# A change to a kernel

A Trainium2 kernel in raw Bass. Each change is traced through the code before it is run; then its result is given, and at the end why.

## The inputs

The reference program's inputs, by name, type and shape:

~~~text
x: float32 [1250, 1024]
src: int32 [21250]
dst: int32 [21250]
edge_type_8: int32 [21250]
edge_weight: float32 [21250]
L0_gnn_wenc: float32 [500, 1024]
L0_gnn_benc: float32 [500]
L0_gnn_wdec: float32 [1024, 500]
L0_gnn_bdec: float32 [1024]
L0_gnn_conv_weight: float32 [500, 500]
L0_gnn_lin_weight: float32 [500, 500]
L0_ffn_w1: float32 [4, 1024, 512]
L0_ffn_b1: float32 [4, 512]
L0_ffn_w2: float32 [4, 512, 1024]
L0_ffn_b2: float32 [4, 1024]
L0_ffn_wr: float32 [1024, 4]
L0_ffn_br: float32 [4]
L1_gnn_weight: float32 [8, 1024, 1024]
L1_gnn_root: float32 [1024, 1024]
L1_gnn_bias: float32 [1024]
L1_gnn_w_gate: float32 [2048, 1024]
L1_gnn_b_gate: float32 [1024]
L1_ffn_gate_w: float32 [8, 1024]
L1_ffn_gate_b: float32 [8]
L1_ffn_expert_bias: float32 [8]
L1_ffn_w1: float32 [8, 1024, 512]
L1_ffn_b1: float32 [8, 512]
L1_ffn_w2: float32 [8, 512, 1024]
L1_ffn_b2: float32 [8, 1024]
~~~

## The kernel

This version passes the check below. Parts that the changes do not touch are left out, as marked.

~~~python
from contextlib import ExitStack
import concourse.bass as bass
import numpy as np
from concourse import mybir
F32 = mybir.dt.float32
F32R = mybir.dt.float32r
BF16 = mybir.dt.bfloat16
I32 = mybir.dt.int32
U32 = mybir.dt.uint32
ALU = mybir.AluOpType
ACT = mybir.ActivationFunctionType
AX = mybir.AxisListType
P = 128
N_NODES = 1250
D = 1024
NT = -(-N_NODES // P)
NPAD = NT * P
# ... lines 18 to 21 left out
EMBP = 512
EMBC = EMBP - 8
KE = EMBP // P
N_EDGES = 21250
ET = -(-N_EDGES // P)
RING = 8
RING0 = 16
BATCH = 4
SCATTERED = 100
# ... lines 31 to 36 stand in the diff
def slot_steps(j, m):
    if j == 0 and m < BARE:
        return ()
    if m == 0:
        return 5, 7
    if j < 2:
# ... lines 43 to 47 left out
assert SLOTS % RING == 0 and slots_before(3, NT) + END == SLOTS
# ... lines 49 to 63 left out
TOKG = [(0, 512), (512, 512), (1024, 256)]
# ... lines 65 to 104 left out
HT = NT // 2
# ... lines 106 to 121 left out
def build(nc, a, out):
    ctx = ExitStack()
    with ctx:
# ... lines 125 to 149 left out
        def place(name, region, shape, dt=F32, skip=0):
            return nc.alloc_sbuf_tensor_at(name, shape, dt, offset=at[region] + 4 * skip)
        X = place("X", "x", [P, NT, D])
        XT = place("XT", "xt", [P, KD, NPAD])
        U = place("U", "u", [P, NT * D])
        W = place("W", "w", [P, 2, 8 * HALF])
        room = place("room", "room", [P, 4, D])
        rows_h2 = XT[:].rearrange("p k n -> p (k n)")[:, 0:RING0 * EMBP].rearrange("p (b n) -> p b n", n=EMBP)
# ... lines 158 to 182 left out
        t3 = place("t3", "xn", [P, HT, HALF])
        u2 = place("u2", "xn", [P, HT, HALF], skip=HT * HALF)
        c21 = [place(f"c21_{b}", r, [P, HALF], skip=n) for b, (r, n) in enumerate((("hot", 0), ("hot", HALF), ("lists", 0)))]
        s1h, s1l, s2h, s2l = (place(f"s{x}", "x", [P, HT, KE, P], F32R, skip=i * HT * HALF) for i, x in enumerate(("1h", "1l", "2h", "2l")))
        s1_raw, s2_raw = (place(f"s{x}_raw", "x", [P, HT, KE, P], skip=i * HT * HALF) for x, i in ((1, 1), (2, 3)))
        stage = [place(f"stage{b}", r, [P, 4, KE, P], F32R) for b, r in enumerate(("b2", "xn"))]
        stage_raw = [place(f"stage_raw{b}", r, [P, 4, KE, P]) for b, r in enumerate(("b2", "xn"))]
        score_rows = place("score_rows", "os", [8, NPAD])
        agg_h = place("agg_h", "xn", [P, 2, KE, P], F32R)
        agg_l = place("agg_l", "xn", [P, 2, KE, P], F32R, skip=D)
# ... lines 193 to 195 left out
        score_ring = place("score_ring", "hot", [8, 2, P])
        xT4 = place("xT4", "os", [P, 2, KD, P])
        gate_h = [place(f"gate_h{h}", r, [P, 8, HALF], F32R) for h, r in enumerate(("xt", "u"))]
        gate_l = [place(f"gate_l{h}", r, [P, 8, HALF], F32R, skip=8 * HALF) for h, r in enumerate(("xt", "u"))]
        gate_raw = [place(f"gate_raw{h}", r, [P, 8, HALF], skip=8 * HALF) for h, r in enumerate(("xt", "u"))]
        unit_raw = place("unit_raw", "w", [P, 8, HALF], skip=8 * HALF)
        y_at = [("room", i * D) for i in range(4)] + [("xn", D), ("xn", 0), ("os", 0)]
# ... lines 203 to 207 left out
        hot01 = place("hot01", "hot", [P, HOTS, P], F32R)
        gate0_half = place("gate0_half", "hot", [P, HALF], skip=HOTS * P)
# ... lines 210 to 216 left out
        agg = U[:, KE * NPAD:].rearrange("p (m n) -> p m n", m=NT)
# ... lines 218 to 245 left out
        before = sb("before", [P, P])
# ... lines 247 to 251 left out
        l_w = place("l_w", "lists", [P, SLOTS], skip=1 * SLOTS)
        l_src = place("l_src", "lists", [P, SLOTS], I32, skip=2 * SLOTS)
        l_row8 = sb("l_row8", [P, SLOTS], I32)
        l_rel = place("l_rel", "lists", [P, SLOTS], skip=3 * SLOTS)
        l_row = sb("l_row", [P, SLOTS])
        l_tile = sb("l_tile", [P, SLOTS], I32)
        l_inv_at = place("l_inv_at", "lists", [P, SLOTS], I32, skip=4 * SLOTS)
        l_inv = sb("l_inv", [P, SLOTS])
        l_tmp = place("l_tmp", "lists", [P, SLOTS], skip=5 * SLOTS)
# ... lines 261 to 266 stand in the diff
        pre = sb("pre", [P, 8, NT])
        prei = sb("prei", [P, 2, NT], I32)
        stats = sb("stats", [P, 2, 2, 6])
        mv = sb("mv", [P, NT, 2])
        std = sb("std", [P, NT])
        rstd = sb("rstd", [P, NT])
# ... lines 273 to 283 left out
        pair_lane_oh = place("pair_lane_oh", "xn", [P, PT, P], F32R)
        pair_val = place("pair_val", "xn", [P, PT, 2, ESLOTS], F32R, skip=PT * P)
        pair_scratch = [0]
        def pairs_of(name, n, dt=F32):
            skip = PT * P + 2 * PT * ESLOTS + pair_scratch[0]
            pair_scratch[0] += -(-n // 8) * 8
            return place(name, "xn", [P, n], dt, skip=skip)
# ... lines 291 to 296 left out
        pair_hot, pair_cum = (pairs_of(f"pair_{x}", E0 * PT) for x in ("hot", "cum"))
# ... lines 298 to 327 left out
        tok_rows = [place(f"tok_rows{i}", r, [P, D], skip=n) for i, (r, n) in enumerate((("u", 0), ("u", D), ("b2", 0), ("hot", 0)))]
# ... lines 329 to 335 left out
        tok_w1h, tok_w1l = (place(f"tok_w1{x}", "xt", [P, KD, HID], F32R, skip=i * 8 * HALF) for i, x in enumerate("hl"))
        tok_w2h, tok_w2l = (place(f"tok_w2{x}", "w", [P, 2 * KH, HALF], F32R, skip=i * 8 * HALF) for i, x in enumerate("hl"))
        tok_raw1 = [place("tok_raw1_0", "room", [P, KD, HID]), place("tok_raw1_1", "x", [P, KD, HID])]
        tok_raw2 = [[place(f"tok_raw2_0{h}", "x", [P, KH, HALF], skip=(8 + 4 * h) * HALF) for h in range(2)],
                    [place("tok_raw2_10", "xt", [P, KH, HALF], skip=16 * HALF), place("tok_raw2_11", "xn", [P, KH, HALF])]]
        tok_out = [place(f"tok_out{b}", "os", [P, D], skip=2 * b * HALF) for b in range(2)]
        tok_x = [place(f"tok_x{b}", "x", [P, D], skip=(16 + 2 * b) * HALF) for b in range(2)]
        pairs = [ctx.enter_context(nc.psum_tensor(f"pair{i}", [P, D], F32)) for i in range(4)]
        banks = [pairs[i // 2][:, (i % 2) * HALF:(i % 2 + 1) * HALF] for i in range(8)]
        a_bank, v_bank, t_bank = banks[0:2], banks[2:4], banks[4:6]
        sum_bank = [banks[2], banks[3], banks[6], banks[7]]
# ... lines 347 to 367 left out
        (rows_in,) = sems(RING0, "rows_in")
# ... lines 369 to 372 left out
        high_ready, low_ready, row_off_ready, hot01_ready = sem("high_ready"), sem("low_ready"), sem("row_off_ready"), sem("hot01_ready")
# ... lines 374 to 387 left out
        hot_ready, slot_added = sem("hot_ready"), sem("slot_added")
        slot_summed = sem("slot_summed")
# ... lines 390 to 474 left out
        def _(sp):
            for dst, src in ((e_dst, a["dst"]), (e_src, a["src"]), (e_typ, a["edge_type_8"]), (e_w, a["edge_weight"])):
                sp.dma_start(dst, src.rearrange("(p t) -> p t", t=ET)).then_inc(edges_in, 16)
            tiles = a["x"][0:(NT - 1) * P, :].rearrange("(m p) d -> p m d", p=P)
            for i in range(2):
                lo, hi = (0, 4) if i == 0 else (4, NT - 1)
                sp.dma_start(X[:, lo:hi, :], tiles[:, lo:hi, :]).then_inc(x_in[i], 16)
# ... lines 482 to 517 left out
            sp.wait_ge(slot_summed, RING0 + SLOTS)
# ... lines 519 to 642 left out
            for m in range(NT):
                if m == 2:
                    sp.wait_ge(slot_summed, RING0 + 2 * SLOTS)
# ... lines 646 to 655 left out
            def weights(new, loads, arrived):
                sp.sem_inc(sp_turn, 1)
# ... lines 658 to 660 left out
                with sp.Else():
                    sp.sem_inc(arrived, 16 * len(loads))
# ... lines 663 to 671 left out
            def load_b1(e, b):
                sp.dma_start(tok_b1[:, b, :], a["L1_ffn_b1"][bass.ds(e, 1), :].rearrange("e n -> (e n)").partition_broadcast(P)).then_inc(tok_b1_in[b], 16)
            def load_b2(e, b):
                sp.dma_start(tok_b2[:, b, :], a["L1_ffn_b2"][bass.ds(e, 1), :].rearrange("e n -> (e n)").partition_broadcast(P)).then_inc(tok_b2_in[b], 16)
# ... lines 676 to 705 left out
        def _(pool):
# ... lines 707 to 730 left out
            for s in range(SLOTS):
                if s >= RING0:
                    pool.wait_ge(slot_summed, s + 1)
                pool.indirect_dma_start(rows_h2[:, s % RING0, :], None, h2_dram,
                                        bass.IndirectOffsetOnAxis(ap=l_src[:, s:s + 1], axis=0)
                                        ).then_inc(rows_in[s % RING0], 16)
# ... lines 737 to 759 left out
            with pool.Fori(0, SLOTS // RING) as i:
                pool.tensor_copy(at_ring[:, 0, :], l_inv_at[:, bass.ds(RING * i, RING)]).then_inc(at_ready, 1)
                pool.wait_ge(at_ready, i + 1)
                pool.sem_inc(issued, 1)
# ... lines 764 to 767 left out
                pool.wait_ge(inv_in, 16 * RING * (i + 1))
                pool.sem_inc(issued, 1)
                pool.tensor_copy(l_inv[:, bass.ds(RING * i, RING)], inv_ring[:, :]).then_inc(inv_kept, 1)
                pool.wait_ge(inv_kept, i + 1)
                pool.sem_inc(issued, 1)
            pool.sem_inc(inv_listed, 1)
# ... lines 774 to 782 left out
            for s in range(SLOTS):
                if s >= RING1:
                    pool.wait_ge(slot_summed, RING0 + SLOTS + s - RING1 + 1)
# ... lines 786 to 804 left out
            pool.sem_inc(tok_out_free, 2)
            for s in range(TSLOTS):
# ... lines 807 to 815 left out
                if s >= 2:
                    pool.wait_ge(out_done[s % 2], 16 * (s // 2))
                    pool.sem_inc(tok_out_free, 1)
# ... lines 819 to 823 left out
        def _(pe):
            mm = nc.tensor.matmul
            pe.sem_inc(slot_summed, RING0)
# ... lines 827 to 841 left out
            def transpose_x1(tiles):
                for m in tiles:
# ... lines 844 to 858 left out
            for g, (lo, n) in enumerate(TOKG):
                pe.wait_ge(t_read, T_LN1 + 2 * min(NT, (lo + n) // P))
                for c in range(KE):
# ... lines 862 to 864 left out
                    for k in range(KD):
                        last = mm(a_bank[q % 2][:, 0:n], w[:, k, c * P:(c + 1) * P], XT[:, k, lo:lo + n],
# ... lines 867 to 876 left out
            def from_h(base, k0, tiles=range(NT), between=lambda: None):
                for m in tiles:
# ... lines 879 to 885 left out
                        between()
            from_h(A_H2, 0, between=next_column)
            assert next(column, None) is None
            for s in range(SLOTS):
                if s in LIN_AT:
                    from_h(A_LIN, KE, [LIN_AT.index(s)])
# ... lines 892 to 903 stand in the diff
                pe.wait_ge(t_read, T_AGG + m + 1)
                for h in range(2):
                    q = V_DEC + 2 * m + h
                    pe.wait_ge(v_read, q - 1)
                    o = v_bank[q % 2]
                    for k in range(KE):
# ... lines 910 to 923 left out
            def route(g):
                lo, cnt = TOKG[g]
                pe.wait_ge(exp_xT_ready, 2 * ((lo + cnt) // P))
                pe.wait_ge(a_read, A_ROUTE + g - 1)
                for k in range(KD):
                    last = mm(a_bank[(A_ROUTE + g) % 2][0:E0, 0:cnt], w_route[:, k, :], XT[:, k, lo:lo + cnt],
# ... lines 930 to 968 left out
            def expert_up(s):
                pe.reg_load([exp_regs[s % 2]], exp_at[0:1, s:s + 1])
                at = exp_index[s % 2] = pe.snap(exp_regs[s % 2], min_val=0, max_val=E0 - 1)
# ... lines 972 to 976 left out
                for k in range(KD):
                    last = mm(up_bank[0][:], exp_xT[:, k, :], exp_w[:, bass.ds(at, 1), 0, k, :].rearrange("p o n -> p (o n)"),
# ... lines 979 to 1085 left out
                                last.then_inc(w_free, 1)
                        last.then_inc(a_full, 1)
            def sum_slot(s):
                p = s // 2
                if s % 2 == 0 and p >= 3:
                    pe.wait_ge(slot_added, SLOTS + p - 2)
# ... lines 1092 to 1098 stand in the diff
                    mm(o[:, cols], hot_s, high[:, cols], start=first, stop=False)
                for h in range(2):
                    cols = slice(h * HALF, (h + 1) * HALF)
                    done = mm(o[:, cols], hot_s, low[:, cols], start=False, stop=last)
                done.then_inc(slot_summed, 1)
            for j in range(4):
# ... lines 1105 to 1237 left out
        def _(act):
            def copy(dst, src, func=ACT.Copy, **kw):
                return nc.scalar.activation(dst, src, func, **kw)
# ... lines 1241 to 1243 left out
            def tile_scaled(row, m, base):
                act.wait_ge(rstd_tile_ready, base + m + 1)
                nc.scalar.activation(row, X[:, m, :], ACT.Identity, scale=rstd[:, m:m + 1], bias=nmr[:, m:m + 1]).then_inc(xn_ready, 1)
# ... lines 1247 to 1253 left out
            def take_x1(m):
                for j in range(2):
                    n = T_LN1 + 2 * m + j
                    act.wait_ge(t_full, n + 1)
                    copy(XT[:, 4 * j:4 * j + 4, m * P:(m + 1) * P],
# ... lines 1259 to 1274 left out
            for g, (lo, n) in enumerate(TOKG):
                for c in range(KE):
                    q = A_ENC + g * KE + c
                    act.wait_ge(a_full, q + 1)
                    nc.scalar.activation(hT[:, c, lo:lo + n], a_bank[q % 2][:, 0:n], ACT.Sigmoid,
# ... lines 1280 to 1283 left out
                            norm1(m + 2)
            for m in range(NT):
                q, k = A_H2 + m, m % 4
                act.wait_ge(a_full, q + 1)
                if m >= 4:
                    act.wait_ge(os_out[k], 16 * (m // 4))
# ... lines 1290 to 1299 stand in the diff
                if s == BIAS_AT + 8:
                    act.wait_ge(bg_t_full, 1)
                    copy(bg_rows[:], t_bank[1][0:2 * E0 * KH, 0:P]).then_inc(bg_kept, 1)
                    act.wait_ge(bg_kept, 1)
                    act.dma_start(bg_dram, bg_rows[:]).then_inc(bg_stored, 16)
                if s == DEC_H_AT:
                    act.wait_ge(w_in[0], 32)
                    act.wait_ge(a_full, A_LIN + NT)
# ... lines 1308 to 1313 stand in the diff
            def piece_h(k):
                copy(wh[:, k, :], raw[:, k, :]).then_inc(wh_ready, 1)
            agg_high(0)
            for m in range(NT + 2):
                if m + 1 < NT:
                    agg_high(m + 1)
# ... lines 1320 to 1324 left out
                if m >= 2:
                    for j in range(2):
                        act.wait_ge(exp_x_full, 2 * (m - 2) + j + 1)
                        copy(XT[:, 4 * j:4 * j + 4, (m - 2) * P:(m - 1) * P],
# ... lines 1329 to 1331 left out
            def expert_xT(s):
                for j in range(2):
                    act.wait_ge(exp_x_full, 2 * NT + 2 * s + j + 1)
                    copy(exp_xT[:, 4 * j:4 * j + 4, :], tx_bank[j][:].rearrange("p (q n) -> p q n", q=4)).then_inc(exp_xT_ready, 1)
            expert_xT(0)
            for s in range(ESLOTS):
# ... lines 1338 to 1347 left out
                copy(exp_hT[:], th_bank[:].rearrange("p (q n) -> p q n", q=4)).then_inc(exp_hT_ready, 1)
# ... lines 1349 to 1356 left out
            def keep_y(r, h, m):
# ... lines 1358 to 1362 left out
                copy(OS[:, k, :], a_bank[(A_Y + j) % 2][:]).then_inc(a_read, 1)
                act.wait_ge(a_read, 2 * NT * r + (A_Y + j + 1))
                at = slice(r, r + 1) if isinstance(r, int) else bass.ds(r, 1)
                act.dma_start(y_dram[m * P:(m + 1) * P, at, h * HALF:(h + 1) * HALF],
                              OS[:, k:k + 1, :]).then_inc(os_out[k], 16)
            for m in range(NT + 2):
# ... lines 1369 to 1376 left out
                if m < NT:
                    for j in range(2):
                        n = T_LN3 + 2 * m + j
                        act.wait_ge(t_full, n + 1)
                        copy(xh[:, m, 4 * j:4 * j + 4, :], t_bank[n % 2][:].rearrange("p (q n) -> p q n", q=4)).then_inc(xh_ready, 1)
            def sums_high(i):
                act.wait_ge(s_ready, S_READY + i + 1)
                for raw_s, high in ((s2_raw[:, i], s2h[:, i]), (s1_raw[:, i], s1h[:, i]),
                                    (stage_raw[i % 2][:, 1], stage[i % 2][:, 0]), (stage_raw[i % 2][:, 3], stage[i % 2][:, 2])):
                    copy(high, raw_s).then_inc(sh_ready, 1)
            def quad_h(r, p):
# ... lines 1388 to 1392 left out
                for k in range(KE):
# ... lines 1394 to 1399 left out
                    copy(sq_h[:, k, :], src[:, k, :]).then_inc(wh_ready, 1)
            def root_h(pieces):
                act.wait_ge(raw_in, 48)
                if pieces[0] == 0:
                    act.sem_inc(wh_ready, 8 * SPLIT_ROOT - pieces_at(REL, M1))
# ... lines 1405 to 1430 left out
            for r in range(1, REL):
                for p in range(7):
                    for i in range(HT):
# ... lines 1434 to 1443 left out
                        if p == M1:
# ... lines 1445 to 1450 left out
                            copy(t3[:, i, :], rel_bank(p, i)[:]).then_inc(a_read, 1)
# ... lines 1452 to 1456 left out
            def keep_gate0(n):
# ... lines 1458 to 1460 left out
                copy(gate0_half[:], v_bank[(V_GATE0 + n) % 2][:]).then_inc(gate0_kept, 1)
# ... lines 1462 to 1465 left out
            for s in range(SLOTS):
                if s >= 1:
                    act.wait_ge(hot01_ready, s)
                nc.scalar.activation(row_off[:], iota_free[:, 0:P], ACT.Abs, bias=l_row[:, s:s + 1], scale=-1.0).then_inc(row_off_ready, 1)
                act.wait_ge(*y_here(s))
                if s >= 3:
                    act.wait_ge(slot_summed, RING0 + SLOTS + s - 2)
                copy(high_y[s % 3][:], rows_y[s % RING1][:], scale=l_inv[:, s:s + 1]).then_inc(high_ready, 1)
                act.wait_ge(row_off_ready, s + 1)
                if s >= HOTS:
                    act.wait_ge(slot_summed, RING0 + SLOTS + s - HOTS + 1)
                nc.scalar.activation(hot01[:, s % HOTS, :], row_off[:], ACT.Relu, bias=ones[:, 0:1], scale=-1.0).then_inc(hot01_ready, 1)
                if s in gate0_after:
                    keep_gate0(gate0_after[s])
                if s + 1 in UNIT_END:
                    j = UNIT_END.index(s + 1) + 1
                    for k in range(KD):
# ... lines 1483 to 1486 left out
                        copy(wh[:, k, :], unit_raw[:, k, :]).then_inc(wh_ready, 1)
            for h in range(2):
                for k in range(KD):
                    if k % 4 == 0:
                        act.wait_ge(*gate_here(2 * h + k // 4))
                    copy(gate_h[h][:, k, :], gate_raw[h][:, k, :]).then_inc(gate_h_ready, 1)
# ... lines 1493 to 1499 left out
            def keep_xT4(m):
                if m >= 2:
                    act.wait_ge(route_full, ROUTED + m - 1)
                for j in range(2):
                    act.wait_ge(x4_full, X4 + 2 * m + j + 1)
                    copy(xT4[:, m % 2, 4 * j:4 * j + 4, :], x4_bank[j][:].rearrange("p (q n) -> p q n", q=4)).then_inc(xT4_ready, 1)
            def keep_scores4(m):
# ... lines 1507 to 1509 left out
                copy(score_ring[0:E1, m % 2, :], route_bank[0:E1, 0:P]).then_inc(score_kept, 1)
            for m in range(NT):
                for j in range(2):
# ... lines 1513 to 1516 left out
                    copy(uh[:, m % 2, 4 * j:4 * j + 4, :], t_bank[q % 2][:].rearrange("p (q n) -> p q n", q=4)).then_inc(uh_ready, 1)
# ... lines 1518 to 1537 left out
            def rows_high(s):
                for j in range(2):
                    act.wait_ge(tx_full, 2 * s + (j + 1))
                    copy(tok_xh[:, 4 * j:4 * j + 4, :], tx_bank[j][:].rearrange("p (q n) -> p q n", q=4)).then_inc(tok_xh_ready, 1)
            def hidden_high(s, b):
                act.wait_ge(th_full, s + 1)
                copy(tok_hh[b][:, :, :], th_bank[:].rearrange("p (q n) -> p q n", q=4), ACT.Relu).then_inc(tok_hh_ready, 1)
            def w1_high(b):
                for k in range(KD):
                    copy(tok_w1h[:, k, :], tok_raw1[b][:, k, :]).then_inc(tok_w1h_ready, 1)
            def w2_high(b):
                for k in range(2 * KH):
                    copy(tok_w2h[:, k, :], tok_raw2[b][k // KH][:, k % KH, :]).then_inc(tok_w2h_ready, 1)
            def if_new(new, work, b, ready):
                act.sem_inc(act_turn, 1)
                with act.If(new != 0):
                    work(b)
                with act.Else():
                    act.sem_inc(ready, 8)
# ... lines 1557 to 1590 left out
        def _(dve):
# ... lines 1592 to 1602 left out
            def second_part(low, high, n, ready):
                dve.wait_ge(*ready)
                v.tensor_tensor(low, t_bank[n % 2][:].rearrange("p (q n) -> p q n", q=4), high.bitcast(F32),
                                ALU.subtract).then_inc(t_read, 1)
# ... lines 1607 to 1611 left out
            def tile_scale(m, base):
                dve.wait_ge(std_tile_ready, base + m + 1)
                link(v.reciprocal(rstd[:, m:m + 1], std[:, m:m + 1]))
                v.scalar_tensor_tensor(nmr[:, m:m + 1], mv[:, m, 0:1], -1.0, rstd[:, m:m + 1], ALU.mult, ALU.mult).then_inc(rstd_tile_ready, 1)
            def sort(key, groups, cols, onehot, cum, pos, bank, full, tmp, far, between=lambda: None, rows=P, least=0):
# ... lines 1617 to 1632 left out
                v.tensor_tensor(pre[:, 1, gs], pre[:, 0, gs], pre[:, 2, gs], ALU.subtract).then_inc(counts_ready, 1)
# ... lines 1634 to 1641 left out
                link(v.tensor_tensor(pre[:, 6, gs], pre[:, 5, gs], pre[:, 4, gs], ALU.subtract))
                link(v.scalar_tensor_tensor(pre[:, 7, gs], pre[:, 6, gs], float(P), bank[:, 0:groups], ALU.mult, ALU.add))
                v.sem_inc(v_read, 1)
                link(v.scalar_tensor_tensor(pre[:, 3, gs], pre[:, 7, gs], 1.0, pre[:, 2, gs], ALU.subtract, ALU.subtract))
                if wide:
                    v.scalar_tensor_tensor(tmp, key, float(groups), far, ALU.is_ge, ALU.mult)
                    link(v.tensor_tensor(by_group(cum), by_group(cum), pre[:, 3, gs].unsqueeze(2).broadcast_to(shape), ALU.add))
                    link(v.tensor_tensor(onehot, cum, onehot, ALU.mult))
                else:
                    for g in range(groups):
                        part = slice(g * cols, (g + 1) * cols)
                        last = v.scalar_tensor_tensor(onehot[:, part], cum[:, part], pre[:, 3, g:g + 1], onehot[:, part], ALU.add, ALU.mult)
                    v.scalar_tensor_tensor(tmp, key, float(groups), far, ALU.is_ge, ALU.mult)
# ... lines 1655 to 1662 left out
            v.sem_inc(wl_ready, 1)
# ... lines 1664 to 1669 left out
            v.tensor_scalar(tok_pad[:], tok_id[:], float(N_NODES + 1), 100.0, ALU.is_ge, ALU.mult)
# ... lines 1671 to 1674 left out
            v.tensor_scalar(e_slot, iota_free[:, 0:ET], float(P), NOWHERE, ALU.mult, ALU.add)
# ... lines 1676 to 1684 left out
            slot_groups(l_tile[:], l_tmp[:], SLOTS, NT)
# ... lines 1686 to 1690 left out
            link(v.scalar_tensor_tensor(e_pack, e_src, float(REL), e_typ, ALU.mult, ALU.add))
            link(v.tensor_scalar(e_pos, e_t1, 1.0, float(1 << ROWSHIFT), ALU.add, ALU.mult))
# ... lines 1693 to 1696 left out
            link(v.scalar_tensor_tensor(e_at, e_lane, float(SLOTS), e_slot, ALU.mult, ALU.add))
            v.sem_inc(scatter_ready, 1)
            dve.wait_ge(list_zero, 16)
            def permute(t, k, first=False):
                if not first:
                    dve.wait_ge(perm_done, t - 3)
                col = (lambda ap: ap[:, t:t + 1]) if isinstance(t, int) else (lambda ap: ap[:, bass.ds(t, 1)])
                v.tensor_scalar(perm_lane[:, k, :], perm_iota[:, 0:P], col(e_lane), None, ALU.is_equal)
                v.tensor_scalar(perm_val[:, k, 0:SLOTS], perm_iota, col(e_slot), col(e_pack), ALU.is_equal, ALU.mult)
                v.tensor_scalar(perm_val[:, k, SLOTS:2 * SLOTS], perm_iota, col(e_slot), col(e_w), ALU.is_equal,
                                ALU.mult).then_inc(perm_ready, 1)
# ... lines 1708 to 1711 left out
            v.tensor_tensor(l_w[:], list_bank[:, SLOTS:2 * SLOTS], l_part[:, :, 1], ALU.add)
# ... lines 1713 to 1718 left out
            link(v.tensor_scalar(l_row[:], l_inv_at[:], 1.0, None, ALU.subtract))
            link(v.tensor_scalar(l_tmp[:], l_row[:], 0.0, None, ALU.max))
            link(v.scalar_tensor_tensor(l_tmp[:], l_tile[:], float(P), l_tmp[:], ALU.mult, ALU.add))
            link(v.scalar_tensor_tensor(l_inv_at[:], l_tmp[:], float(REL), l_rel[:], ALU.mult, ALU.add))
            v.sem_inc(list_ready, 1)
            def make_hots(lo):
                col = lambda ap: ap[:, lo:lo + BATCH]
                ks = slice(lo % RING, lo % RING + BATCH)
                def wide(ap, n):
                    return ap.unsqueeze(2).broadcast_to([P, BATCH, n])
                def iota(n):
                    return sum_iota[:, 0:n].unsqueeze(1).broadcast_to([P, BATCH, n])
# ... lines 1731 to 1745 stand in the diff
            for lo in range(0, RING, BATCH):
# ... lines 1747 to 1756 stand in the diff
                    if m == 0:
                        dve.wait_ge(bias_in, 16)
                    link(v.tensor_tensor(X[:, m, :], X[:, m, :], b_dec, ALU.add))
                add_slots(lo)
                if lo + RING < SLOTS:
                    make_hots(lo + RING)
                if lo in range(DEC_L_AT, DEC_L_AT + 16, BATCH):
                    for i in range((lo - DEC_L_AT) // 2, (lo - DEC_L_AT) // 2 + 2):
# ... lines 1765 to 1771 stand in the diff
            def agg_low(m):
                second_part(agg_l[:, m % 2, :, :], agg_h[:, m % 2, :, :], T_AGG + m, (xh_ready, m + 1))
            def keep_route(g):
                lo, cnt = TOKG[g]
                dve.wait_ge(a_full, A_ROUTE + g + 1)
                v.tensor_copy(score_rows[0:E0, lo:lo + cnt], a_bank[(A_ROUTE + g) % 2][0:E0, 0:cnt]).then_inc(a_read, 1)
            agg_low(0)
            for m in range(NT):
# ... lines 1780 to 1787 left out
                if m == NT - 1:
                    link(v.tensor_scalar(X[:, m, :], X[:, m, :], pad_mask[:], None, ALU.mult))
# ... lines 1790 to 1793 left out
            v.tensor_scalar(pair_far[:], iota_free[:, 0:PT], 0.0, NOWHERE, ALU.mult, ALU.add)
            for k in range(TOP0):
                v.tensor_copy(pair_id[:, k * NT:(k + 1) * NT], tok_id[:])
                v.tensor_scalar(pair_k[:, k * NT:(k + 1) * NT], tok_id[:], 0.0, float(k), ALU.mult, ALU.add)
# ... lines 1798 to 1805 left out
            v.sem_inc(v_read, 1)
# ... lines 1807 to 1813 left out
            v.tensor_tensor(gsm[:, 0, :], top[:, :, 1], top[:, :, 0], ALU.subtract).then_inc(gate_exp_in, 1)
# ... lines 1815 to 1817 left out
            def gate_values():
# ... lines 1819 to 1821 left out
                link(v.tensor_tensor(gsm[:, 4, :], gsm[:, 3, :], gsm[:, 1, :], ALU.mult))
# ... lines 1823 to 1833 left out
            v.tensor_tensor(pair_val[:, :, 0, :], pair_in_slot, per_pair(pair_id[:], ESLOTS), ALU.mult)
            v.tensor_tensor(pair_val[:, :, 1, :], pair_in_slot, per_pair(pair_k[:], ESLOTS), ALU.mult)
# ... lines 1836 to 1840 left out
            link(v.tensor_scalar(exp_at[:], pair_sum[:], -1.0, float(E0 - 1), ALU.mult, ALU.add))
            v.sem_inc(exp_of_ready, 1)
            dve.wait_ge(v_full, V_LIST0 + 1)
            listed = v_bank[V_LIST0 % 2][:, 0:ESLOTS]
            v.tensor_scalar(exp_list[:], listed, 1.0, 0.0, ALU.subtract, ALU.max)
            link(v.tensor_scalar(pair_sum[:], listed, 0.0, float(1 << 14), ALU.is_equal, ALU.mult))
            link(v.scalar_tensor_tensor(pair_sum[:], v_bank[V_LIST0 % 2][:, ESLOTS:2 * ESLOTS], 1.0, pair_sum[:], ALU.mult, ALU.add))
            link(v.scalar_tensor_tensor(pair_sum[:], listed, float(TOP0), pair_sum[:], ALU.mult, ALU.add))
            link(v.tensor_scalar(exp_put[:], pair_sum[:], float(TOP0), None, ALU.subtract))
            v.sem_inc(v_read, 1)
            v.sem_inc(exp_list_ready, 1)
            def piece_l(unit, k):
                dve.wait_ge(wh_ready, 8 * unit + (k + 1))
                v.tensor_tensor(wl[:, k, :], raw[:, k, :], wh[:, k, :].bitcast(F32), ALU.subtract).then_inc(wl_ready, 1)
# ... lines 1855 to 1882 left out
            for s in range(ESLOTS):
# ... lines 1884 to 1887 left out
                v.tensor_tensor(exp_h[:], exp_h[:], exp_bg[:, 1, :], ALU.subtract).then_inc(exp_hm_ready, 1)
# ... lines 1889 to 1911 left out
            def sums(i, steps):
                def part(x, m, c):
                    return x[:, m, KE * c:KE * (c + 1), :].bitcast(F32)
                lo, hi = i, HT + i
# ... lines 1916 to 1922 left out
                if 1 in steps:
# ... lines 1924 to 1928 left out
                    v.tensor_tensor(s4, s4, part(xl, lo, 1), ALU.add).then_inc(s_ready, 1)
            def sums_low(i):
                dve.wait_ge(s_ready, S_READY + i + 1)
                for n, (raw_s, high, low) in enumerate((
# ... lines 1933 to 1936 left out
                    last = v.tensor_tensor(low, raw_s, high.bitcast(F32), ALU.subtract)
                last.then_inc(sl_ready, 1)
            def quad_l(r, p):
                src = {M1: quad11, M2: quad21, M6: quad11, M7: quad12, M4: quad21, M5: quad11, M3: quad22}[p]
                for k in range(KE):
# ... lines 1942 to 1947 left out
                    v.tensor_tensor(sq_l[:, k, :], src[:, k, :], sq_h[:, k, :].bitcast(F32), ALU.subtract).then_inc(wl_ready, 1)
# ... lines 1949 to 1967 left out
            for r in range(1, REL):
                for p in range(7):
                    if p == M2:
                        for q in (12, 22):
                            dve.wait_ge(*quad_here(q, r))
                        combine(quad12, quad22, quad12, ALU.subtract)
# ... lines 1974 to 1976 left out
                    if p == M6:
                        combine(quad21, quad21, quad11, ALU.subtract)
                        dve.wait_ge(combined, combined_at(r) + 3)
                        combine(quad11, quad22, quad11, ALU.subtract)
                        dve.wait_ge(combined, combined_at(r) + 4)
                    for i in range(HT):
                        if i == HT - 1:
# ... lines 1984 to 1987 left out
                            else:
                                v.sem_inc(wl_ready, 8 * SPLIT_ROOT - pieces_at(REL, M1))
                                for k in range(KD):
# ... lines 1991 to 1996 left out
                                    v.tensor_tensor(wl[:, k, :], raw[:, k, :], wh[:, k, :].bitcast(F32), ALU.subtract).then_inc(wl_ready, 1)
# ... lines 1998 to 2017 left out
                            sum_into(t3[:, i, :], r, p, i, t3[:, i, :]).then_inc(sums_read, 1)
                        elif p == M3 and not (r + 1 == REL and i == HT - 1):
                            dve.wait_ge(sums_read, summed_at(r) + 4 * HT + i + 1)
                            sum_into(u2[:, i, :], r, p, i, u2[:, i, :]).then_inc(sums_read, 1)
            pair_regs = [dve.alloc_register(f"pair_tile{k}") for k in range(BATCH)]
            def pair_tiles(lo):
# ... lines 2024 to 2030 stand in the diff
                dve.wait_ge(slot_summed, RING0 + SLOTS + 2 * p + 2)
                dve.wait_ge(slot_added, SLOTS + p)
                dve.wait_ge(v_read, V_ROOT + evicted)
                v.tensor_tensor(u_rows[:, bass.ds(tile, 1), :], sum_pair[p % 3][:].rearrange("p (o n) -> p o n", o=1),
                                u_rows[:, bass.ds(tile, 1), :], ALU.add).then_inc(slot_added, 1)
            def evict(q, added):
                j, m = divmod(q, NT)
# ... lines 2038 to 2040 left out
                dve.wait_ge(slot_added, SLOTS + added)
                v.tensor_tensor(u_rows[:, m, cols], o[:], u_rows[:, m, cols], ALU.add).then_inc(v_read, 1)
            AHEAD = 3
            tiles = {}
            def step(s, evicted):
                if s % BATCH == 2:
                    tiles[0], tiles[1] = pair_tiles(s - 2)
                if s % 2 == 0 and s > 0:
                    add_pair((s - 2) // 2, tiles[((s - 2) // 2) % 2], min(evicted, 2 * NT))
# ... lines 2050 to 2059 left out
            for j in range(4):
# ... lines 2061 to 2066 left out
                for i in range(CHANGE if j < 3 else END):
# ... lines 2068 to 2071 left out
                    if i == CHANGE - AHEAD - 1 and j < 3:
                        for k in range(KD):
                            dve.wait_ge(wh_ready, 8 * (SPLIT_ROOT + j + 1) + (k + 1))
                            v.tensor_tensor(wl[:, k, :], unit_raw[:, k, :], wh[:, k, :].bitcast(F32), ALU.subtract).then_inc(wl_ready, 1)
            add_pair(PAIRS - 1, tiles[1], 2 * NT)
            dve.wait_ge(slot_added, SLOTS + PAIRS)
            v.sem_inc(agg_ready, 1)
            dve.wait_ge(gate0_kept, G_KEPT + 2 * NT)
            v.sem_inc(v_read, 2 * NT)
            def gate_low(k):
                dve.wait_ge(gate_h_ready, k + 1)
                h, k8 = divmod(k, KD)
                v.tensor_tensor(gate_l[h][:, k8, :], gate_raw[h][:, k8, :], gate_h[h][:, k8, :].bitcast(F32), ALU.subtract).then_inc(gate_l_ready, 1)
# ... lines 2085 to 2100 left out
            for m in range(NT):
# ... lines 2102 to 2110 left out
                link(v.tensor_scalar(xn_tile[:, b, :], x3_tile[:, b, :], mv[:, m, 0:1], rstd[:, m:m + 1], ALU.subtract, ALU.mult))
                dve.wait_ge(tanh_ready, m + 1)
                link(v.tensor_tensor(mixed[:, b, :], mixed[:, b, :], xn_tile[:, b, :], ALU.subtract))
# ... lines 2114 to 2125 left out
            def first_w1_low(pieces):
                for k in pieces:
                    dve.wait_ge(tok_w1h_ready, k + 1)
                    v.tensor_tensor(tok_w1l[:, k, :], tok_raw1[0][:, k, :], tok_w1h[:, k, :].bitcast(F32),
                                    ALU.subtract).then_inc(tok_w1l_ready, 1)
            v.sem_inc(tok_w1l_ready, 1)
# ... lines 2132 to 2145 left out
            v.sem_inc(slot_exp_ready, 1)
            v.sem_inc(tok_out_ready, 2)
            v.sem_inc(tok_w2l_ready, 1)
# ... lines 2149 to 2157 left out
            v.tensor_tensor(tok_perm_val[:], tok_in_slot, tok_id[:].unsqueeze(2).broadcast_to([P, NT, TCOLS]),
                            ALU.mult).then_inc(tok_perm_ready, 1)
# ... lines 2160 to 2165 left out
            v.sem_inc(v_read, 1)
            v.sem_inc(tok_list_ready, 1)
# ... lines 2168 to 2172 left out
            def rows_low(s):
                for j in range(2):
                    part = (slice(None), slice(4 * j, 4 * j + 4), slice(None))
                    dve.wait_ge(tok_xh_ready, 2 * s + (j + 1))
                    v.tensor_tensor(tok_xl[part], tx_bank[j][:].rearrange("p (q n) -> p q n", q=4), tok_xh[part].bitcast(F32),
                                    ALU.subtract).then_inc(tx_read, 1)
# ... lines 2179 to 2182 left out
            def hidden_low(s, b):
                dve.wait_ge(tok_hh_ready, s + 1)
                v.scalar_tensor_tensor(tok_hl[b][:, :, :], th_bank[:].rearrange("p (q n) -> p q n", q=4), 0.0,
                                       tok_hh[b][:, :, :].bitcast(F32), ALU.max, ALU.subtract).then_inc(tok_hl_ready, 1)
            def w1_low(s, b):
                for k in range(KD):
                    dve.wait_ge(tok_w1h_ready, 8 * s + (k + 1))
                    v.tensor_tensor(tok_w1l[:, k, :], tok_raw1[b][:, k, :], tok_w1h[:, k, :].bitcast(F32),
                                    ALU.subtract).then_inc(tok_w1l_ready, 1)
            def w2_low(s, b):
                for k in range(2 * KH):
                    dve.wait_ge(tok_w2h_ready, 8 * s + (k + 1))
                    v.tensor_tensor(tok_w2l[:, k, :], tok_raw2[b][k // KH][:, k % KH, :], tok_w2h[:, k, :].bitcast(F32),
                                    ALU.subtract).then_inc(tok_w2l_ready, 1)
            def if_new(new, work, s, b, ready):
                dve.sem_inc(dve_turn, 1)
                with dve.If(new != 0):
                    work(s, b)
                with dve.Else():
                    dve.sem_inc(ready, 8)
# ... lines 2203 to 2262 left out
~~~

## The check

Each version is built for the chip and then run in the instruction-level simulator with its race detector on. The run must end, and the outputs must be finite and agree with the reference within bounds. A version can fail by a data race, a semaphore race, a deadlock, NaN or inf, wrong values, a read of memory that it has not written, or a refusal by the build. The simulator fills memory that was never written with NaN and refuses most reads of bytes that still belong to an earlier tile.

## Change 1, to the kernel above

~~~diff
--- before.py
+++ after.py
@@ -31,6 +31,8 @@
 PAIRS = (N_EDGES + NT * (2 * P - 1)) // (2 * P)
 SLOTS = 2 * PAIRS
 RING1 = 7
+HIGHS = 4
+AHEAD0 = 3
 HOTS = 4
 CHANGE, END = 4, 6
 BARE = 3
@@ -261,6 +263,9 @@
         at_ring = sb("at_ring", [P, 2, RING], I32)
         inv_ring = sb("inv_ring", [P, RING])
         hot = XN[:, 0, :].rearrange("p (c n) -> p c n", n=P)
+        hot_unit = place("hot_unit", "xn", [P, RING, P], F32R)
+        low_h2 = place("low_h2", "xt", [P, RING0, EMBP], F32R)
+        high_h2 = place("high_h2", "xt", [P, HIGHS, EMBP], F32R, skip=RING0 * EMBP)
         hot1 = place("hot1", "hot", [P, RING, P], BF16)
         hotr = sb("hotr", [P, RING, REL], BF16)
         count = sb("count", [P, NT, REL])
@@ -892,12 +897,19 @@
                 if s == BIAS_AT + 4:
                     pe.wait_ge(gelu_b_ready, 1)
                     nc.tensor.transpose(t_bank[1][0:2 * E0 * KH, 0:P], bg_up[:].rearrange("p j n -> p (j n)"), ident[:]).then_inc(bg_t_full, 1)
-                if s >= 4:
-                    pe.wait_ge(slot_added, s - 3)
+                pair, odd = divmod(s, 2)
+                o = sum_bank[pair % 4]
+                if not odd and pair >= 4:
+                    pe.wait_ge(slot_added, pair - 3)
                 pe.wait_ge(hot_ready, s + 1)
-                pe.wait_ge(rows_in[s % RING0], 16 * (s // RING0 + 1))
-                mm(sum_bank[s % 4][:, EMBC:EMBP], hot1[:, s % RING, :], hotr[:, s % RING, :], start=True, stop=True)
-                mm(sum_bank[s % 4][:, 0:EMBC], hot[:, s % RING, :], rows_h2[:, s % RING0, 0:EMBC], start=True, stop=True).then_inc(slot_summed, 1)
+                mm(o[:, EMBC:EMBP], hot1[:, s % RING, :], hotr[:, s % RING, :], start=not odd, stop=False)
+                if not odd:
+                    pe.wait_ge(rows_in[s % RING0], 16 * (s // RING0 + 1))
+                    mm(o[:, 0:EMBC], hot[:, s % RING, :], rows_h2[:, s % RING0, 0:EMBC], start=False, stop=False).then_inc(slot_summed, 1)
+                else:
+                    pe.wait_ge(low_ready, pair + 1)
+                    mm(o[:, 0:EMBC], hot_unit[:, s % RING, :], high_h2[:, pair % HIGHS, 0:EMBC], start=False, stop=False)
+                    mm(o[:, 0:EMBC], hot_unit[:, s % RING, :], low_h2[:, s % RING0, 0:EMBC], start=False, stop=True).then_inc(slot_summed, 1)
             def transpose_agg(m):
                 transpose4(T_AGG + m, [agg[:, m, c * P:(c + 1) * P] for c in range(KE)])
             def decode(m):
@@ -1092,7 +1104,7 @@
                 o = sum_pair[p % 3]
                 first, last = s % 2 == 0, s % 2 == 1
                 pe.wait_ge(hot01_ready, s + 1)
-                pe.wait_ge(low_ready, s + 1)
+                pe.wait_ge(low_ready, PAIRS + s + 1)
                 hot_s, high, low = hot01[:, s % HOTS, :], high_y[s % 3], low_y[s % RING1]
                 for h in range(2):
                     cols = slice(h * HALF, (h + 1) * HALF)
@@ -1290,10 +1302,21 @@
                 copy(OS[:, k, :], a_bank[q % 2][:]).then_inc(a_read, 1)
                 act.wait_ge(a_read, q + 1)
                 act.dma_start(h2_dram[m * P:(m + 1) * P, :], OS[:, k, :]).then_inc(os_out[k], 16)
+            def high_rows(pair):
+                s = 2 * pair + 1
+                act.wait_ge(rows_in[s % RING0], 16 * (s // RING0 + 1))
+                if pair >= HIGHS:
+                    act.wait_ge(slot_summed, RING0 + 2 * (pair - HIGHS) + 2)
+                copy(high_h2[:, pair % HIGHS, :], rows_h2[:, s % RING0, :], scale=l_w[:, s:s + 1]).then_inc(high_ready, 1)
             for s in range(SLOTS):
                 if s % BATCH == 0:
                     act.wait_ge(hot1_ready, s // BATCH + 1)
-                copy(hot[:, s % RING, :], hot1[:, s % RING, :], scale=l_w[:, s:s + 1]).then_inc(hot_ready, 1)
+                if s % 2 == 0:
+                    copy(hot[:, s % RING, :], hot1[:, s % RING, :], scale=l_w[:, s:s + 1]).then_inc(hot_ready, 1)
+                else:
+                    copy(hot_unit[:, s % RING, :], hot1[:, s % RING, :]).then_inc(hot_ready, 1)
+                if s % 2 == 1 and s >= 2 * AHEAD0 + 1:
+                    high_rows(s // 2 - AHEAD0)
                 if s == BIAS_AT:
                     act.wait_ge(consts_in, 16 * 7)
                     nc.scalar.activation(bg_up[:, 1, :], bg_up[:, 0, :], ACT.Gelu).then_inc(gelu_b_ready, 1)
@@ -1308,6 +1331,8 @@
                 if s in range(DEC_H_AT, DEC_H_AT + 16, 2):
                     k, h = divmod((s - DEC_H_AT) // 2, 2)
                     copy(dec_h[:, k, h, :], dec_raw[:, k, h, :]).then_inc(wh_ready, 1)
+            for pair in range(PAIRS - AHEAD0, PAIRS):
+                high_rows(pair)
             def agg_high(m):
                 act.wait_ge(t_full, T_AGG + m + 1)
                 copy(agg_h[:, m % 2, :, :], t_bank[(T_AGG + m) % 2][:].rearrange("p (q n) -> p q n", q=4)).then_inc(xh_ready, 1)
@@ -1731,15 +1756,21 @@
                 v.tensor_tensor(hotr[:, ks, :], iota(REL), wide(col(l_rel), REL), ALU.is_equal)
                 v.tensor_tensor(hot1[:, ks, :], iota(P), wide(col(l_row), P), ALU.is_equal).then_inc(hot1_ready, 1)
             tile_regs = [dve.alloc_register(f"tile{k}") for k in range(BATCH)]
+            def low_rows(pair):
+                s = 2 * pair + 1
+                dve.wait_ge(high_ready, pair + 1)
+                v.scalar_tensor_tensor(low_h2[:, s % RING0, :], rows_h2[:, s % RING0, :], l_w[:, s:s + 1],
+                                       high_h2[:, pair % HIGHS, :].bitcast(F32), ALU.mult, ALU.subtract).then_inc(low_ready, 1)
             def add_slots(lo):
-                regs = [tile_regs[s % BATCH] for s in range(lo, lo + BATCH)]
-                dve.reg_load(regs, l_tile[0:1, lo:lo + BATCH])
-                tiles = [dve.snap(r, min_val=0, max_val=NT - 1) for r in regs]
-                for s, t in zip(range(lo, lo + BATCH), tiles):
-                    dve.wait_ge(slot_summed, RING0 + s + 1)
-                    if s > 0:
-                        dve.wait_ge(slot_added, s)
-                    v.tensor_tensor(agg[:, bass.ds(t, 1), :], sum_bank[s % 4][:].rearrange("p (o n) -> p o n", o=1),
+                dve.reg_load(tile_regs, l_tile[0:1, lo:lo + BATCH])
+                tiles = [dve.snap(r, min_val=0, max_val=NT - 1) for r in tile_regs[0::2]]
+                for pair, t in zip(range(lo // 2, lo // 2 + 2), tiles):
+                    if pair + 2 < PAIRS:
+                        low_rows(pair + 2)
+                    dve.wait_ge(slot_summed, RING0 + 2 * pair + 2)
+                    if pair > 0:
+                        dve.wait_ge(slot_added, pair)
+                    v.tensor_tensor(agg[:, bass.ds(t, 1), :], sum_bank[pair % 4][:].rearrange("p (o n) -> p o n", o=1),
                                     agg[:, bass.ds(t, 1), :], ALU.add).then_inc(slot_added, 1)
             dve.wait_ge(t_read, T_LN1 + 2 * NT)
             link(v.tensor_copy(sum_iota, iota_free[:, 0:P]))
@@ -1747,10 +1778,12 @@
                 make_hots(lo)
             v.memset(agg, 0.0).then_inc(agg_zero, 1)
             dve.wait_ge(agg_zero, 1)
+            for pair in range(2):
+                low_rows(pair)
             for lo in range(0, SLOTS, BATCH):
                 if lo in LIN_AT:
                     m = LIN_AT.index(lo)
-                    dve.wait_ge(slot_added, lo)
+                    dve.wait_ge(slot_added, lo // 2)
                     dve.wait_ge(a_full, A_LIN + m + 1)
                     v.tensor_tensor(agg[:, m, :], a_bank[(A_LIN + m) % 2][:], agg[:, m, :], ALU.add).then_inc(a_read, 1)
                     dve.wait_ge(a_read, A_LIN + m + 1)
@@ -1765,7 +1798,8 @@
                         k, h = divmod(i, 2)
                         dve.wait_ge(wh_ready, 8 * SPLIT_DEC + i + 1)
                         v.tensor_tensor(dec_l[:, k, h, :], dec_raw[:, k, h, :], dec_h[:, k, h, :].bitcast(F32), ALU.subtract).then_inc(wl_ready, 1)
-            dve.wait_ge(slot_added, SLOTS)
+            dve.wait_ge(slot_added, PAIRS)
+            v.sem_inc(slot_added, SLOTS - PAIRS)
             v.sem_inc(agg_ready, 1)
             link(v.tensor_scalar(count[:], agg[:, :, EMBC:EMBP], 1.0, None, ALU.max))
             v.reciprocal(count[:], count[:]).then_inc(inv_ready, 1)
@@ -2024,7 +2058,7 @@
                 dve.reg_load(pair_regs, l_tile[0:1, lo:lo + BATCH])
                 return [dve.snap(r, min_val=0, max_val=NT - 1) for r in pair_regs[0::2]]
             def serve(s):
-                dve.wait_ge(high_ready, s + 1)
+                dve.wait_ge(high_ready, PAIRS + s + 1)
                 v.scalar_tensor_tensor(low_y[s % RING1][:], rows_y[s % RING1][:], l_inv[:, s:s + 1],
                                        high_y[s % 3][:].bitcast(F32), ALU.mult, ALU.subtract).then_inc(low_ready, 1)
             def add_pair(p, tile, evicted):
~~~

### Trace

1. The diff, in its order.
 - Constants HIGHS=4 and AHEAD0=3.
 - New SBUF names `hot_unit` (region xn), `low_h2` and `high_h2` (region xt).
 - PE slot loop: banks `sum_bank[pair % 4]`, two slots per bank, with waits on `slot_added`, `rows_in` and `low_ready`.
 - PE `sum_slot`: `low_ready` threshold raised by PAIRS.
 - ACT: `high_rows`, the even/odd split of the hot copies, and a tail of three `high_rows`.
 - DVE: `low_rows`, `add_slots` by pair, two early `low_rows`, the LIN_AT wait halved, the closing `slot_added` count padded.
 - DVE `serve`: `high_ready` threshold raised by PAIRS.

2. Constants. PAIRS = (21250 + 10*255)//256 = 23800//256 = 92, so SLOTS = 184. 184 % 8 = 0 and 184 % 4 = 0, so the batches come out whole.

3. Do the new names fit? XT holds 8*1280 = 10240 words per partition. `low_h2` takes 16*512 = 8192, the bytes of `rows_h2`. `high_h2` takes words 8192 to 10239, ending exactly at the region's end. `hot_unit` holds 8*128 = 1024 words, the size of `XN[:, 0, :]`; with XN at the start of its region (its line is left out) the two share bytes, but even slots use `hot` and odd slots use `hot_unit`, each at its own index. Before the first read, odd `hot_unit` entries are written by ACT, `high_h2` by `high_rows`, and `low_h2` by `low_rows`. No other user of the top of xt is visible at this time, and ACT has already waited on `a_full` for every encoder group that reads XT.

4. Does the pair accumulate correctly in one bank? Even slot: the `hotr` matmul has `start=not odd`, True, so it clears the bits of the bank and writes columns 504:512. The next matmul, start=False, finds clear bits in 0:504 and overwrites. The odd slot's three matmuls then add. That is the rule on the Trainium skill's PSUM page: the first matmul clears the whole bank's bits, and later ones overwrite where the bit is clear and add where it is set. The arithmetic is sound: w*row splits into high plus low, each with a one-hot of ones.

5. Bank reuse. Pair 4 uses bank 0 and waits `slot_added` >= 1, pair 0 added. Pair 91 waits >= 88, pair 87 added, the same bank 91 % 4 = 3. Closed.

6. Row ring. Pool's slot 17 waits `slot_summed` >= 18 = 16 + 2, slots 0 and 1 summed. The increment for slot 1 is on the `low_h2` matmul, after ACT's read and DVE's in-place write. The `high_h2` ring: pair 4 waits 16 + 0 + 2 = 18, pair 0 done. Both close on the printed waits.

7. Hot ring. `make_hots(8)` is issued after `add_slots(0)`, whose waits reach 16 + 2*1 + 2 = 20, slots 0 to 3 summed, so entries 0 to 3 are free. Summing implies ACT has read `hot1`, since PE waits for `hot_ready`. Closed.

8. Counts passed on to later phases. The slot phase gives `high_ready` and `low_ready` 92 each, and later waits use PAIRS + s + 1. `slot_added` reaches 92, then `v.sem_inc(slot_added, SLOTS - PAIRS)` makes it 184, matching later SLOTS + p. `slot_summed` still rises by 184. Any users in the left-out lines cannot be checked.

9. Can the first trips of ACT and DVE both proceed? DVE program order is:
 - `make_hots(0)`, `make_hots(4)`: each ends `.then_inc(hot1_ready, 1)`, so `hot1_ready` = 2.
 - memset of `agg`, wait `agg_zero`.
 - `for pair in range(2): low_rows(pair)`, with `dve.wait_ge(high_ready, pair + 1)`.
 - the loop at lo=0: `add_slots(0)`, then `make_hots(lo + RING)`, that is `make_hots(8)`, which would make `hot1_ready` 3.

 ACT program order by slot:
 - s=0: wait `hot1_ready` >= 1; s=4: wait >= 2. Both pass.
 - s=1, 3, 5: the condition `s >= 2 * AHEAD0 + 1`, that is s >= 7, is false, so no `high_rows`.
 - s=7: `high_rows(7 // 2 - 3)` = `high_rows(0)`, so `high_ready` = 1.
 - s=8: `s % BATCH == 0`, so `act.wait_ge(hot1_ready, 8 // 4 + 1)`, that is >= 3.
 - s=9: `high_rows(1)`, which would make `high_ready` 2.

 DVE passes `low_rows(0)` at `high_ready` 1 and then, in `low_rows(1)`, waits for `high_ready` >= 2. That increment sits behind ACT's wait at s=8 for `hot1_ready` >= 3. The third `hot1_ready` increment sits behind `low_rows(1)` on DVE. Each queue waits on a later instruction of the other.

10. Can another source break the cycle? PE takes slot 0 and slot 1 (`low_ready` >= 1 is met), then slot 2, then stops at slot 3 on `low_ready` >= 2. PE increments neither of the two semaphores in this phase. A spare `hot1_ready` increment in a left-out line would let ACT read hots not yet made, in the original as well; none is printed. The later use of `high_ready` starts from PAIRS, which fits a start from zero. Nothing printed releases the cycle.

11. Would the steady state hold even past the prologue? At lo, `add_slots(lo)` calls `low_rows(lo/2 + 2)`, needing ACT's `high_rows` at s = 2*(lo/2 + 2) + 7 = lo + 11. DVE has by then made hots only up to slot lo + 7. At lo=40: ACT needs the batch 48 to 51, made after `add_slots(40)`. The same cycle would recur in each such trip, so the lead on ACT is too long for a ring of 8. The tail (`high_rows` 89 to 91 after the loop) is never reached.

12. Remaining operands: the DVE op reads SBUF rows, a [P,1] scalar and an SBUF second input, all starting at the same partition, and writes SBUF. The matmul outputs stay in one bank. Nothing here is an obvious refusal.

13. Weighing. PSUM accumulation, ring reuse and counter totals close. The wait cycle between `high_ready` >= 2 on DVE and `hot1_ready` >= 3 on ACT depends on no timing and arises at the second pair. The forecast is that the run stops there, before any output is written.

Verdict before the run: it deadlocks (chance of passing: 3 in 100).

### Result

The version deadlocked.

~~~text
DeadlockException: Deadlock detected!
simulate(): machine quiescent with 52 timeline(s) still parked — deadlock:
  core 0 I-14450: parked on SemWait { wait: SyncWait { sync_type: semaphore, id: 189, ant_name: Some("hot1_ready"), wait_mode: sem_ge_imm, wait_value: Some(3), wait_reg: None }, receive_overhead_ns: 8 }
  core 0 I-1509: parked on SemWait { wait: SyncWait { sync_type: semaphore, id: 192, ant_name: Some("slot_summed"), wait_mode: sem_ge_imm, wait_value: Some(20), wait_reg: None }, receive_overhead_ns: 8 }
  core 0 I-18918: parked on SemWait { wait: SyncWait { sync_type: semaphore, id: 161, ant_name: Some("high_ready"), wait_mode: sem_ge_imm, wait_value: Some(2), wait_reg: None }, receive_overhead_ns: 7 }
[cut]
~~~

## Trying a fix

Step 9 found this cycle: `hot1_ready` 3 is ACT at slot 8, `high_ready` 2 is DVE in `low_rows(1)`. `slot_summed` 20 is Pool at slot 19; the rest is cut. As step 11 shows, the lead recurs, so every `high_rows(pair)` must precede ACT's next batch wait: `AHEAD0 = 0`.

~~~diff
--- before.py
+++ after.py
@@ -33,5 +33,5 @@
 RING1 = 7
 HIGHS = 4
-AHEAD0 = 3
+AHEAD0 = 0
 HOTS = 4
 CHANGE, END = 4, 6
~~~

Before `make_hots(lo + RING)` DVE needs at most `high_rows(lo // 2 + 3)`. ACT now issues it at slot lo + 7, before its batch wait at lo + 8. The tail becomes empty, and the totals stay at 92. The four-deep high ring waits only for pair - 4, which needs no later hot batch. The risk is a fault that the first one hid, in a left-out user of the xt region or of the shared counters. Chance of passing: 80 in 100.

The patched version passed the check.

The pass confirms that `AHEAD0 = 0` breaks the cycle with DVE's lead of two pairs kept; the patched version was not run on a chip. It cures the fault and gives up ACT's lag of three pairs. The cause's "every `high_rows(pair)` must precede ACT's next batch wait" is too wide: pairs 0 and 1 need only precede the wait at slot 8, and pairs 90 and 91 have no later batch wait.

## Why change 1 failed

The deciding rule comes from the code: a circular wait across two in-order queues. Before the change, `add_slots(lo)` on DVE waited on other engines only for sums through slot lo + 3, whose hots were already made, and had no wait on ACT's split of later rows. The Trainium skill's page on debugging hangs lists unsatisfiable semaphore waits as a cause, so a chip would hang too.

The trace in hindsight. The forecast was right, and step 9 decided it. Step 10 rested on no left-out line incrementing `hot1_ready` in time to release ACT at slot 8, and the parked wait settles that doubt. Step 11's count holds for `low_rows(lo/2 + 2)`, but the same call of `add_slots` also needs `low_rows(lo/2 + 3)`, whose `high_rows` the change put at slot lo + 13; no run reached it. Step 3 assumed that XN starts its region, and step 8 left unseen users of the shifted counters open. The deadlock settles neither; the patched version keeps both arrangements and passes the check.

To carry over. When a change delays one engine's production by a fixed number of slots and another engine consumes it ahead of its own work, compare lag plus lead with the ring that the consumer refills later in its own order. Here the deepest need, pair lo/2 + 3, came at slot lo + 13 while hots reached only lo + 7.
